# A change to a kernel

A Trainium2 kernel in raw Bass. Each change is traced through the code before it is run; then its result is given, and at the end why.

## The inputs

From the reference program:

~~~python
kernel_name = 'mk_adj_resnorm_d2_adj_r2_d7da6c'
~~~

The reference program's inputs, by name, type and shape:

~~~text
x: float32 [128, 64, 384]
adj: float32 [128, 64, 64]
L0_gnn_wq: float32 [384, 384]
L0_gnn_bq: float32 [384]
L0_gnn_wk: float32 [384, 384]
L0_gnn_bk: float32 [384]
L0_gnn_wv: float32 [384, 384]
L0_gnn_bv: float32 [384]
L0_gnn_wo: float32 [384, 384]
L0_gnn_bo: float32 [384]
L0_gnn_w1: float32 [384, 1536]
L0_gnn_b1: float32 [1536]
L0_gnn_w2: float32 [1536, 384]
L0_gnn_b2: float32 [384]
L0_gnn_alpha1: float32 [384]
L0_gnn_gamma1: float32 [384]
L0_gnn_alpha2: float32 [384]
L0_gnn_gamma2: float32 [384]
L1_gnn_Wq: float32 [384, 384]
L1_gnn_Wk: float32 [384, 384]
L1_gnn_Wv: float32 [384, 384]
L1_gnn_bv: float32 [384]
L1_gnn_Wo: float32 [384, 384]
L1_gnn_bo: float32 [384]
~~~

## The kernel

This version passes the check below. Parts that the changes do not touch are left out, as marked.

~~~python
from contextlib import ExitStack
import concourse.bass as bass
from concourse import mybir
F32 = mybir.dt.float32
F32R = mybir.dt.float32r
ALU = mybir.AluOpType
ACT = mybir.ActivationFunctionType
AX_X = mybir.AxisListType.X
P = 128
GRAPHS, NODES, D = 128, 64, 384
TOKENS = GRAPHS * NODES
TILES = 2
GROUP = TILES * P
GB = GROUP // NODES
NG = TOKENS // GROUP
KT = D // P
H0, H1 = 8, 12
DH0, DH1 = D // H0, D // H1
F = 1536
FC = F // P
FP = FC // 2
RING = 3
EPS_RMS, EPS_LN = 1e-6, 1e-5
ROOT = float(D) ** -0.5
# ... lines 25 to 36 left out
def wait(eng, sem, value):
    if not isinstance(value, int) or value > 0:
        eng.wait_ge(sem, value)
def layer0(nc, x, xT, adj, w, w_next, x2, shared):
    VW = DH0 + 1
    VE = H0 // 2 * VW
    with ExitStack() as ctx:
        def sb(name, shape, dt=F32):
            return ctx.enter_context(nc.sbuf_tensor(name, shape, dt))
        def sem(name):
            return ctx.enter_context(nc.semaphore(name))
        bank = [ctx.enter_context(nc.psum_tensor(f"a_bank{i}", [P, 512], F32)) for i in range(8)]
        A, B, ACC = bank[0:3], bank[3:6], bank[6:8]
        wide = {"wq": D, "wk": D, "wv": 2 * VE, "wo": D, "w1": F, "w2": D}
        tall = {n: FC if n == "w2" else KT for n in wide}
        W = {n: [sb(f"a_{n}_{s}", [P, tall[n], wide[n]], F32R) for s in ("hi", "lo")] for n in ("w1", "w2")}
# ... lines 53 to 71 left out
        STAGE_AT = sum(n for name, n in sizes[:[name for name, _ in sizes].index("q")])
# ... lines 73 to 98 left out
        qk_mm, v_mm, s_mm, pt_mm, pv_mm, ct_mm, o_mm, x1t_mm, f1_mm, f2_mm = (
            sem(n) for n in ("qk_mm", "v_mm", "s_mm", "pt_mm", "pv_mm", "ct_mm", "o_mm", "x1t_mm", "f1_mm", "f2_mm"))
        w_hi, xt_hi, q_done, x1t_hi, silu_done, hid_hi, exp_done, pt_done, ctxt_hi, sq1_done, sq2_done, sq3_done = (
            sem(n) for n in ("w_hi", "xt_hi", "q_done", "x1t_hi", "silu_done", "hid_hi", "exp_done", "pt_done",
                             "ctxt_hi", "sq1_done", "sq2_done", "sq3_done"))
        w_lo, kbias_set, xt_lo, k_done, x1t_lo, v_done, hid_lo, biased, maxed, shifted, rden_done, ctx_done = (
            sem(n) for n in ("w_lo", "kbias_set", "xt_lo", "k_done", "x1t_lo", "v_done", "hid_lo", "biased", "maxed",
                             "shifted", "rden_done", "ctx_done"))
        ctxt_lo, y1_done, x1_scaled, y2_done, z_scaled, z_done, mean_done, x2_done = (
# ... lines 108 to 113 left out
        SLOT = KT * 2 * shared["VE1"]
# ... lines 115 to 125 left out
        def stage(piece):
            return work[:, STAGE_AT + piece[6] * SLOT:STAGE_AT + piece[6] * SLOT + KT * piece[5]]
# ... lines 128 to 139 left out
        def pieces_of(piece):
            return 16 * (2 * KT if piece[0] == "wv" else 1)
        def halves(piece, s):
            return piece[2][s][:, :, 0:piece[5]]
        def part(i, s):
            name, _, t, c, n = second[i]
            return W[name][s][:, t, c:c + n]
        SECOND = (range(0, 8), range(8, 16), range(16, len(second)))
        N_CONST = 7 + len(rows) + 4
        block = ctx.enter_context(nc.Block())
        @block.sync
        def _(sp):
            def load_xt(g):
                wait(sp, xt_lo, g)
                for k in range(KT):
                    sp.dma_start(xt_raw[:, k * GROUP:(k + 1) * GROUP], xT[k, g]).then_inc(xt_loaded, 16)
            def load_adj(g):
                wait(sp, biased, TILES * g)
                sp.dma_start(adj_in[:], adj[g]).then_inc(adj_loaded, 16)
            def load_x(g):
                wait(sp, y1_done, TILES * g)
                sp.dma_start(x_bo, x[g]).then_inc(x_loaded, 16)
# ... lines 162 to 171 left out
            def store(g):
                sp.wait_ge(x2_done, TILES * (g + 1))
                sp.dma_start(x2[g], z).then_inc(x2_stored, 16)
# ... lines 175 to 203 left out
            def load_third():
                sp.wait_ge(third_set, 1)
                for i, piece in enumerate(third):
                    load_piece(sp, piece, third_loaded[i], DH1)
            def step(g, att=True, ffn=True, late=True, more=True):
                if att:
                    if more:
                        load_xt(g + 1)
                    if not ffn:
                        load_second(SECOND[0])
                    for t in range(TILES):
                        swap_v(g, t)
                    if not ffn:
                        load_second(range(SECOND[1][0], len(second)))
                    if more:
                        load_adj(g + 1)
                elif ffn:
                    load_third()
                if late:
                    store(g - 2)
                if ffn:
                    load_res(g - 1)
                if att and more:
                    load_x(g + 1)
# ... lines 228 to 234 left out
            sp.wait_ge(x2_stored, 16 * NG)
        @block.tensor
        def _(pe):
            def mm3(out, lhs, rhs, first, last):
                for n, (a, b) in enumerate(((0, 0), (1, 0), (0, 1))):
                    r = pe.matmul(out, lhs[a], rhs[b], start=first and n == 0, stop=last and n == 2)
                return r
            def qk(g):
                wait(pe, xt_lo, g + 1)
                for u in range(3):
                    if isinstance(g, int) and g == 0:
                        pe.wait_ge(w_lo, 1 if u == 0 else 2)
                    if isinstance(g, int) and g == 1:
                        pe.wait_ge(*((q_done, u + 1) if u < 2 else (k_done, 1)))
                    elif not isinstance(g, int) or g > 1:
                        pe.wait_ge(silu_done, FP * (g - 1) - 2 + u)
                    for s in range(2):
                        m = 2 * u + s
                        n, m = ("wq", m) if m < KT else ("wk", m - KT)
                        for k in range(KT):
                            r = mm3(A[u][:, s * GROUP:(s + 1) * GROUP],
                                    [W[n][j][:, k, m * P:(m + 1) * P] for j in range(2)],
                                    [xt[j][:, k, :] for j in range(2)], k == 0, k == KT - 1)
                    r.then_inc(qk_mm, 1)
            def values(g, t, ffn):
                if isinstance(g, int) and g == 0:
                    pe.wait_ge(w_lo, 3)
                if t == 0:
                    wait(pe, ctxt_lo, TILES * g)
                elif ffn:
                    pe.wait_ge(x1t_lo, TILES * (g - 1) + 1)
                out = B[2 if t == 0 else 0]
                for k in range(KT):
                    r = mm3(out[:, 0:2 * VE], [xt[j][:, k, t * P:(t + 1) * P] for j in range(2)],
                            [W["wv"][j][:, k, :] for j in range(2)], k == 0, k == KT - 1)
                r.then_inc(v_mm, 1)
            def scores(g, t, ffn):
                if t == 0:
                    pe.wait_ge(q_done, 2 * (g + 1))
                    pe.wait_ge(k_done, g + 1)
                    if ffn:
                        pe.wait_ge(x1t_lo, TILES * g)
                else:
                    pe.wait_ge(v_done, TILES * g + 1)
                out = B[1 + t]
                for k in range(KT):
                    b0, b1_, h = SPAN0[k]
                    for s in range(2):
                        n = TILES * t + s
                        r = pe.matmul(out[64 * s:64 * s + 64, h * NODES:(h + b1_ - b0) * NODES],
                                      q[:, k, n * NODES:(n + 1) * NODES],
                                      k_blocks[:, n, b0:b1_, :].rearrange("p b n -> p (b n)"),
                                      start=k == 0, stop=k == KT - 1, skip_group_check=True)
                r.then_inc(s_mm, 1)
            def turn_p(g, t):
                if t == 1:
                    pe.wait_ge(biased, TILES * (g + 1))
                if isinstance(g, int) and g == 0:
                    pe.wait_ge(const_loaded, 16 * N_CONST)
                pe.wait_ge(exp_done, TILES * g + t + 1)
                if t == 0:
                    pe.wait_ge(v_done, TILES * g + 2)
                for h in range(H0 // 2):
                    r = pe.transpose(B[2 * t][:, h * P:(h + 1) * P], prob[:, t, h * P:(h + 1) * P], ident[:])
                r.then_inc(pt_mm, 1)
            def pv(g, t):
                pe.wait_ge(pt_done, TILES * g + t + 1)
                if t == 1:
                    pe.wait_ge(pt_done, TILES * g + 1)
                pe.wait_ge(v_swapped[t], 32 * (g + 1))
                pe.wait_ge(v_kept, TILES * g + t + 1)
                if t == 0:
                    pe.wait_ge(biased, TILES * g + 1)
                out = B[1 - t]
                for h in range(H0 // 2):
                    for s in range(2):
                        n = TILES * t + s
                        vv = v_pairs[:, n, :].rearrange("p (r h c) -> p h r c", r=2, h=H0 // 2)[:, h]
                        r = pe.matmul(out[64 * s:64 * s + 64, h * 2 * VW:(h + 1) * 2 * VW].rearrange("p (r c) -> p r c", r=2),
                                      pt[:, t, h * P + 64 * s:h * P + 64 * s + 64], vv, start=True, stop=True,
                                      skip_group_check=True)
                r.then_inc(pv_mm, 1)
            def turn_ctx(g, t):
                pe.wait_ge(ctx_done, TILES * g + t + 1)
                if t == 1:
                    pe.wait_ge(pt_done, TILES * g + 2)
                for k in range(KT):
                    r = pe.transpose(B[1 + t][:, k * P:(k + 1) * P], ctxt[:, t, k * P:(k + 1) * P], ident[:])
                r.then_inc(ct_mm, 1)
            def attn_out(g, t):
                if isinstance(g, int) and g == 0:
                    pe.wait_ge(w_lo, 4)
                pe.wait_ge(ctxt_lo, TILES * g + t + 1)
                if t == 0:
                    pe.wait_ge(ctx_done, TILES * g + 2)
                for k in range(KT):
                    r = mm3(B[t][:, 0:D], [ctx_t[j][:, t, k * P:(k + 1) * P] for j in range(2)],
                            [W["wo"][j][:, k, :] for j in range(2)], k == 0, k == KT - 1)
                r.then_inc(o_mm, 1)
            def turn_x1(f, t):
                pe.wait_ge(x1_done, TILES * f + t + 1)
                for k in range(KT):
                    r = pe.transpose(B[t][:, k * P:(k + 1) * P], x1[:, t, k * P:(k + 1) * P], ident[:])
                r.then_inc(x1t_mm, 1)
            def ffn1(f, p, att):
                if isinstance(f, int) and f == 0 and p == 0:
                    pe.wait_ge(second_lo, len(second))
                if p == 0:
                    pe.wait_ge(x1t_lo, TILES * (f + 1))
                if p < 3 and att:
                    pe.wait_ge(*((q_done, 2 * (f + 1) + p + 1) if p < 2 else (k_done, f + 2)))
                else:
                    pe.wait_ge(silu_done, FP * f + p - 2)
                for s in range(2):
                    m = 2 * p + s
                    for k in range(KT):
                        r = mm3(A[p % 3][:, s * GROUP:(s + 1) * GROUP],
                                [W["w1"][j][:, k, m * P:(m + 1) * P] for j in range(2)],
                                [x1_t[j][:, k, :] for j in range(2)], k == 0, k == KT - 1)
                r.then_inc(f1_mm, 1)
            def ffn2(f, p):
                pe.wait_ge(hid_lo, FP * f + p + 1)
                if p == 0:
                    wait(pe, y2_done, TILES * f)
# ... lines 359 to 365 left out
            def step(g, att=True, ffn=True, more=True):
                f = g - 1
                if att:
                    qk(g)
                if ffn:
                    for t in range(TILES):
                        turn_x1(f, t)
                if att:
                    for t in range(TILES):
                        values(g, t, ffn)
                if ffn:
                    ffn1(f, 0, att)
                    ffn1(f, 1, att)
                if att:
                    for t in range(TILES):
                        scores(g, t, ffn)
                if ffn:
                    ffn2(f, 0)
                    ffn1(f, 2, att)
                    ffn2(f, 1)
                    ffn1(f, 3, att)
                if att:
                    for t in range(TILES):
                        turn_p(g, t)
                if ffn:
                    ffn2(f, 2)
                if att:
                    for t in range(TILES):
                        pv(g, t)
                if ffn:
                    ffn1(f, 4, att)
                    ffn2(f, 3)
                if att:
                    for t in range(TILES):
                        turn_ctx(g, t)
                if ffn:
                    ffn1(f, 5, att)
                    ffn2(f, 4)
                if att:
                    for t in range(TILES):
                        attn_out(g, t)
                if ffn:
                    ffn2(f, 5)
# ... lines 409 to 415 left out
        def _(act):
            def high(piece, loaded, done):
                act.wait_ge(loaded, pieces_of(piece))
                act.activation(halves(piece, 0), stage(piece).rearrange("p (k c) -> p k c", k=KT), ACT.Copy).then_inc(done, 1)
            def second_high(i):
                act.wait_ge(second_loaded[i % len(spare)], 16 * (i // len(spare) + 1))
                act.activation(part(i, 0), spare[i % len(spare)][:, 0:second[i][4]], ACT.Copy).then_inc(second_hi, 1)
            def split_x(g):
                act.wait_ge(xt_loaded, 16 * KT * (g + 1))
                wait(act, v_mm, TILES * g)
                act.activation(xt[0][:].rearrange("p k n -> p (k n)"), xt_raw, ACT.Copy).then_inc(xt_hi, 1)
            def take_q(g):
                wait(act, s_mm, TILES * g)
                act.wait_ge(qk_mm, 3 * g + 1)
                for m in range(2):
                    r = act.activation(q[:, m, :], A[0][:, m * GROUP:(m + 1) * GROUP], ACT.Identity, bias=bq[:, m:m + 1])
                r.then_inc(q_done, 1)
                act.wait_ge(qk_mm, 3 * g + 2)
                act.activation(q[:, 2, :], A[1][:, 0:GROUP], ACT.Identity, bias=bq[:, 2:3])
                for b in range(*SPAN0[0][:2]):
                    r = act.activation(k_blocks[:, :, b, :], A[1][:, GROUP:2 * GROUP].rearrange("p (g n) -> p g n", g=GB),
                                       ACT.Identity, bias=kbias[:, b:b + 1], scale=mask[:, b:b + 1])
                r.then_inc(q_done, 1)
            def keep_v(g, t):
                a, b = TILES * t, TILES * t + 1
                act.wait_ge(v_done, TILES * g + t + 1)
                act.activation(v_pairs[0:64, a, 0:VE], v_nat[0:64, t, 0:VE], ACT.Copy)
                act.activation(v_pairs[64:P, b, VE:2 * VE], v_nat[64:P, t, VE:2 * VE], ACT.Copy).then_inc(v_kept, 1)
# ... lines 444 to 448 left out
            def hidden(f, p):
# ... lines 450 to 458 left out
                act.activation(hid[0][:, p % RING, :], silu[:, p % 2, :], ACT.Copy).then_inc(hid_hi, 1)
            def exp(g, t):
                act.wait_ge(shifted, TILES * g + t + 1)
                act.activation(prob[:, t, :], prob[:, t, :], ACT.Exp).then_inc(exp_done, 1)
            def take_pt(g, t):
                act.wait_ge(pt_mm, TILES * g + t + 1)
                wait(act, pv_mm, TILES * (g - 1) + t + 1)
                act.activation(pt[:, t, :], B[2 * t][:, :], ACT.Copy).then_inc(pt_done, 1)
            def ctxt_high(g, t):
                act.wait_ge(ct_mm, TILES * g + t + 1)
                wait(act, o_mm, TILES * (g - 1) + t + 1)
                act.activation(ctx_t[0][:, t, :], B[1 + t][:, 0:D], ACT.Copy).then_inc(ctxt_hi, 1)
            def square(src, done, out, result, n, t, junk, bias=0.0):
                act.wait_ge(done, n)
                act.activation(junk, src[:, t, :], ACT.Square, bias=bias, scale=ROOT, accum_out=out[:, t:t + 1]).then_inc(result, 1)
# ... lines 474 to 480 left out
            def step(g, att=True, ffn=True, late=True, more=True):
                f, e = g - 1, g - 2
                fresh = att and not ffn
                if att:
                    take_q(g)
                if ffn:
                    for t in range(TILES):
                        x1t_high(f, t)
                if late:
                    for t in range(TILES):
                        square(z, mean_done, ssq3, sq3_done, 2 * (e + 1), t, ctxt[:, t, :], bias=nmean_c[:, t:t + 1])
                if ffn:
                    hidden(f, 0)
                if att:
                    for t in range(TILES):
                        keep_v(g, t)
                if ffn:
                    hidden(f, 1)
                if fresh:
                    for i in SECOND[0]:
                        second_high(i)
                if att:
                    for t in range(TILES):
                        exp(g, t)
                if ffn:
                    hidden(f, 2)
                if att:
                    for t in range(TILES):
                        take_pt(g, t)
                if ffn:
                    hidden(f, 3)
                    hidden(f, 4)
                if att and more:
                    split_x(g + 1)
                if fresh:
                    for i in SECOND[1]:
                        second_high(i)
                if att:
                    for t in range(TILES):
                        ctxt_high(g, t)
                if ffn:
                    hidden(f, 5)
                if fresh:
                    for i in SECOND[2]:
                        second_high(i)
                if att:
                    for t in range(TILES):
                        square(x1, y1_done, ssq1, sq1_done, TILES * g + t + 1, t, ctxt[:, t, :])
                elif ffn:
                    for i in range(4):
                        high(third[i], third_loaded[i], third_hi)
                if ffn:
                    for t in range(TILES):
                        square(z, y2_done, ssq2, sq2_done, TILES * f + t + 1, t, silu[:, t, 0:D])
# ... lines 535 to 542 left out
        def _(dve):
# ... lines 544 to 546 left out
            def low(piece, hi, count, done):
                dve.wait_ge(hi, count)
                dve.tensor_tensor(halves(piece, 1), stage(piece).rearrange("p (k c) -> p k c", k=KT),
                                  halves(piece, 0).bitcast(F32), ALU.subtract).then_inc(done, 1)
            def split_second(i):
                dve.wait_ge(second_hi, i + 1)
                dve.tensor_tensor(part(i, 1), spare[i % len(spare)][:, 0:second[i][4]], part(i, 0).bitcast(F32),
                                  ALU.subtract).then_inc(second_lo, 1)
            def split_x(g):
                dve.wait_ge(xt_hi, g + 1)
                dve.tensor_tensor(xt[1][:].rearrange("p k n -> p (k n)"), xt_raw,
                                  xt[0][:].bitcast(F32).rearrange("p k n -> p (k n)"), ALU.subtract).then_inc(xt_lo, 1)
            def take_k(g):
                dve.wait_ge(qk_mm, 3 * g + 3)
                wait(dve, s_mm, TILES * g)
                for k in (1, 2):
                    for b in range(*SPAN0[k][:2]):
                        r = dve.tensor_scalar(k_blocks[:, :, b, :],
                                              A[2][:, (k - 1) * GROUP:k * GROUP].rearrange("p (g n) -> p g n", g=GB),
                                              bk[:, k:k + 1], mask[:, b:b + 1], ALU.add, ALU.mult)
                r.then_inc(k_done, 1)
            def x1t_low(f, t):
                dve.wait_ge(x1t_hi, TILES * f + t + 1)
                hi, lo = (x1_t[j][:, :, t * P:(t + 1) * P] for j in range(2))
                dve.tensor_tensor(lo, B[t][:, 0:D].rearrange("p (k n) -> p k n", k=KT), hi.bitcast(F32),
                                  ALU.subtract).then_inc(x1t_lo, 1)
            def take_v(g, t):
                dve.wait_ge(v_mm, TILES * g + t + 1)
                wait(dve, v_swapped[t], 32 * g)
                wait(dve, v_kept, TILES * (g - 1) + t + 1)
                wait(dve, pv_mm, TILES * (g - 1) + t + 1)
                dve.tensor_tensor(v_nat[:, t, :], B[2 if t == 0 else 0][:, 0:2 * VE],
                                  bv[:].rearrange("p r h c -> p (r h c)"), ALU.add).then_inc(v_done, 1)
            def hidden_low(f, p):
                dve.wait_ge(hid_hi, FP * f + p + 1)
                dve.tensor_tensor(hid[1][:, p % RING, :], silu[:, p % 2, :], hid[0][:, p % RING, :].bitcast(F32),
                                  ALU.subtract).then_inc(hid_lo, 1)
            def soften(g, t):
                s = prob[:, t, :].rearrange("p (h n) -> p h n", h=H0)
                dve.wait_ge(s_mm, TILES * g + t + 1)
                if t == 0:
                    dve.wait_ge(adj_loaded, 16 * (g + 1))
                wait(dve, pt_mm, TILES * (g - 1) + t + 1)
                dve.scalar_tensor_tensor(out=s, in0=B[1 + t][:, :].rearrange("p (h n) -> p h n", h=H0), scalar=SCALE0,
                                         in1=adj_in[:, t, :].unsqueeze(1).broadcast_to([P, H0, NODES]),
                                         op0=ALU.mult, op1=ALU.add).then_inc(biased, 1)
                dve.wait_ge(biased, TILES * g + t + 1)
                dve.tensor_reduce(smax[:, t, :], s, AX_X, ALU.max).then_inc(maxed, 1)
                dve.wait_ge(maxed, TILES * g + t + 1)
                dve.tensor_tensor(s, s, smax[:, t, :].unsqueeze(2).broadcast_to([P, H0, NODES]),
                                  ALU.subtract).then_inc(shifted, 1)
            def take_ctx(g, t):
                o = B[1 - t][:, 0:2 * VE].rearrange("p (h c) -> p h c", c=VW)
                dve.wait_ge(pv_mm, TILES * g + t + 1)
                dve.reciprocal(rden[:, t, :], o[:, :, DH0]).then_inc(rden_done, 1)
                dve.wait_ge(rden_done, TILES * g + t + 1)
                wait(dve, ct_mm, TILES * (g - 1) + t + 1)
                dve.tensor_tensor(ctxt[:, t, :].rearrange("p (h c) -> p h c", h=H0), o[:, :, 0:DH0],
                                  rden[:, t, :].unsqueeze(2).broadcast_to([P, H0, DH0]), ALU.mult).then_inc(ctx_done, 1)
            def ctxt_low(g, t):
                dve.wait_ge(ctxt_hi, TILES * g + t + 1)
                dve.tensor_tensor(ctx_t[1][:, t, :], B[1 + t][:, 0:D], ctx_t[0][:, t, :].bitcast(F32),
                                  ALU.subtract).then_inc(ctxt_lo, 1)
# ... lines 610 to 616 left out
            def scale_x1(g, t):
                dve.wait_ge(rstd1_done, g + 1)
                dve.scalar_tensor_tensor(out=x1[:, t, :], in0=x1[:, t, :], scalar=rstd1[:, t:t + 1], in1=rows["alpha1"][:],
                                         op0=ALU.mult, op1=ALU.mult).then_inc(x1_scaled, 1)
# ... lines 621 to 655 left out
            def step(g, att=True, ffn=True, late=True, more=True):
                f, e = g - 1, g - 2
                fresh = att and not ffn
                if ffn:
                    for t in range(TILES):
                        x1t_low(f, t)
                if att:
                    take_k(g)
                    for t in range(TILES):
                        take_v(g, t)
                elif ffn:
                    dve.wait_ge(o_mm, TILES * NG)
                    dve.memset(stage(third[2]), 0.0).then_inc(third_set, 1)
                if late:
                    layer_norm(e)
                if ffn:
                    hidden_low(f, 0)
                    hidden_low(f, 1)
                if fresh:
                    for i in SECOND[0]:
                        split_second(i)
                if att:
                    for t in range(TILES):
                        soften(g, t)
                if ffn:
                    hidden_low(f, 2)
                if ffn:
                    hidden_low(f, 3)
                if att:
                    for t in range(TILES):
                        take_ctx(g, t)
                if ffn:
                    hidden_low(f, 4)
                if att and more:
                    split_x(g + 1)
                if fresh:
                    for i in SECOND[1]:
                        split_second(i)
                if att:
                    for t in range(TILES):
                        ctxt_low(g, t)
                if ffn:
                    hidden_low(f, 5)
                if fresh:
                    for i in SECOND[2]:
                        split_second(i)
                if att:
                    for t in range(TILES):
                        take_y1(g, t)
                    for t in range(TILES):
                        scale_x1(g, t)
                elif ffn:
                    for i in range(4):
                        low(third[i], third_hi, i + 1, third_lo)
                if ffn:
                    for t in range(TILES):
                        take_y2(f, t)
                    rms_norm(f)
# ... lines 714 to 727 left out
            def add_row(tensor, row, t):
                return pool.tensor_tensor(tensor[:, t, :], tensor[:, t, :], rows[row][:], ALU.add)
# ... lines 730 to 744 left out
            def step(g, att=True, ffn=True, late=True, more=True):
                f, e = g - 1, g - 2
                if late:
                    root(e, ssq3, sq3_done, ms3, ms3_done, eps_ln, rstd3, rstd3_done)
                if ffn:
                    bias_res(f)
                if att:
                    bias_x(g)
                if att:
                    root(g, ssq1, sq1_done, ms1, ms1_done, eps_rms, rstd1, rstd1_done)
                    for t in range(TILES):
                        pool.wait_ge(x1_scaled, TILES * g + t + 1)
                        add_row(x1, "gamma1", t).then_inc(x1_done, 1)
                if ffn:
                    root(f, ssq2, sq2_done, ms2, ms2_done, eps_rms, rstd2, rstd2_done)
                if att:
                    for t in range(TILES):
                        pool.wait_ge(x1_done, TILES * g + t + 1)
                        wait(pool, y2_done, TILES * (g - 1) + t + 1)
                        pool.tensor_tensor(x1_b2[:, t, :], x1[:, t, :], rows["b2"][:], ALU.add).then_inc(x1b2_done, 1)
# ... lines 765 to 771 left out
def layer1(nc, x2, adj, out, shared):
    VW = DH1 + 1
    VE = H1 // 2 * VW
    S = H1 * NODES
    with ExitStack() as ctx:
        def sb(name, shape, dt=F32):
            return ctx.enter_context(nc.sbuf_tensor(name, shape, dt))
        def sem(name):
            return ctx.enter_context(nc.semaphore(name))
        one = [ctx.enter_context(nc.psum_tensor(f"b_bank{i}", [P, 512], F32)) for i in range(4)]
        two = [ctx.enter_context(nc.psum_tensor(f"b_banks{i}", [P, 1024], F32)) for i in range(2)]
        W = {n: shared["W"][n.lower()] for n in ("Wq", "Wk", "Wv", "Wo")}
# ... lines 784 to 802 left out
        xt_mm, qk_mm, v_mm, s_mm, pt_mm, pv_mm, ct_mm, o_mm = (sem("b_" + n) for n in (
            "xt_mm", "qk_mm", "v_mm", "s_mm", "pt_mm", "pv_mm", "ct_mm", "o_mm"))
        xt_hi, q_done, exp_done, pt_done, ctxt_hi = (sem("b_" + n) for n in (
            "xt_hi", "q_done", "exp_done", "pt_done", "ctxt_hi"))
        xt_lo, k_done, v_done, biased, maxed, magnitude, rden_done, rden_masked, ctx_done, ctxt_lo = (
            sem("b_" + n) for n in ("xt_lo", "k_done", "v_done", "biased", "maxed", "magnitude", "rden_done",
                                    "rden_masked", "ctx_done", "ctxt_lo"))
        y_done, mean_done, out_done, sq_done = (sem("b_" + n) for n in ("y_done", "mean_done", "out_done", "sq_done"))
        half_set, bias_done, v_kept, shifted, var_done, rstd_done, res_done = (sem("b_" + n) for n in (
            "half_set", "bias_done", "v_kept", "shifted", "var_done", "rstd_done", "res_done"))
        block = ctx.enter_context(nc.Block())
        @block.sync
        def _(sp):
            def load_x(g):
                wait(sp, xt_mm, TILES * g)
                sp.dma_start(x_in[:], x2[g]).then_inc(x_loaded, 16)
            def load_res(g):
                wait(sp, y_done, TILES * g)
                sp.dma_start(res[:], x2[g]).then_inc(res_loaded, 16)
            def load_adj(g):
                wait(sp, bias_done, g)
                sp.dma_start(adj_in[:], adj[g]).then_inc(adj_loaded, 16)
            def swap_v(g, t):
                a, b = TILES * t, TILES * t + 1
                sp.wait_ge(v_done, TILES * g + t + 1)
                sp.dma_start(v_pairs[64:P, a, VE:2 * VE], v_nat[0:64, t, VE:2 * VE]).then_inc(v_swapped[t], 16)
                sp.dma_start(v_pairs[0:64, b, 0:VE], v_nat[64:P, t, 0:VE]).then_inc(v_swapped[t], 16)
            def store(g):
                sp.wait_ge(out_done, TILES * (g + 1))
                sp.dma_start(out[g], y[:]).then_inc(out_stored, 16)
            load_x(0)
            load_adj(0)
            def step(g, front=True, back=True, late=True, more=True):
                if front and more:
                    load_x(g + 1)
                if late:
                    store(g - 2)
                if back:
                    load_res(g - 1)
                if front:
                    for t in range(TILES):
                        swap_v(g, t)
                    if more:
                        load_adj(g + 1)
            step(0, back=False, late=False)
            step(1, late=False)
            with sp.Fori(2, NG - 1) as g:
                step(g)
            step(NG - 1, more=False)
            step(NG, front=False)
            step(NG + 1, front=False, back=False)
            sp.wait_ge(out_stored, 16 * NG)
        @block.tensor
        def _(pe):
            def mm3(out, lhs, rhs, first, last):
                for n, (a, b) in enumerate(((0, 0), (1, 0), (0, 1))):
                    r = pe.matmul(out, lhs[a], rhs[b], start=first and n == 0, stop=last and n == 2)
                return r
            def turn_x(g, t):
                pe.wait_ge(x_loaded, 16 * (g + 1))
                wait(pe, k_done, g)
                for k in range(KT):
                    r = pe.transpose(one[1 + t][:, k * P:(k + 1) * P], x_in[:, t, k * P:(k + 1) * P], ident[:])
                r.then_inc(xt_mm, 1)
            def qk(g):
                pe.wait_ge(xt_lo, TILES * (g + 1))
                wait(pe, ctxt_lo, TILES * (g - 1))
                for u in range(3):
                    for s in range(2):
                        m = 2 * u + s
                        n, m = ("Wq", m) if m < KT else ("Wk", m - KT)
                        for k in range(KT):
                            r = mm3(one[u][:, s * GROUP:(s + 1) * GROUP],
                                    [W[n][j][:, k, m * P:(m + 1) * P] for j in range(2)],
                                    [xt[j][:, k, :] for j in range(2)], k == 0, k == KT - 1)
                    r.then_inc(qk_mm, 1)
            def values(g, t):
                if t == 0:
                    wait(pe, y_done, TILES * (g - 1))
                else:
                    pe.wait_ge(q_done, 2 * g + 1)
                out = one[3 if t == 0 else 0]
                for k in range(KT):
                    r = mm3(out[:, 0:2 * VE], [xt[j][:, k, t * P:(t + 1) * P] for j in range(2)],
                            [W["Wv"][j][:, k, :] for j in range(2)], k == 0, k == KT - 1)
                r.then_inc(v_mm, 1)
            def scores(g, t, back):
                pe.wait_ge(q_done, 2 * (g + 1))
                pe.wait_ge(k_done, g + 1)
                if back:
                    pe.wait_ge(pt_done, TILES * (g - 1) + t + 1)
                for k in range(KT):
                    b0, b1_, h = SPAN1[k]
                    for s in range(2):
                        n = TILES * t + s
                        r = pe.matmul(two[t][64 * s:64 * s + 64, h * NODES:(h + b1_ - b0) * NODES],
                                      q[:, k, n * NODES:(n + 1) * NODES],
                                      k_blocks[:, n, b0:b1_, :].rearrange("p b n -> p (b n)"),
                                      start=True, stop=True, skip_group_check=True)
                r.then_inc(s_mm, 1)
            def turn_p(g, t):
                pe.wait_ge(exp_done, TILES * g + t + 1)
                if t == 0:
                    wait(pe, y_done, TILES * g)
                for h in range(H1 // 2):
                    r = pe.transpose(two[t][:, h * P:(h + 1) * P], prob[:, t, h * P:(h + 1) * P], ident[:])
                r.then_inc(pt_mm, 1)
            def pv(g, t, front):
                pe.wait_ge(pt_done, TILES * g + t + 1)
                pe.wait_ge(v_swapped[t], 32 * (g + 1))
                pe.wait_ge(v_kept, TILES * g + t + 1)
                if front:
                    pe.wait_ge(*((q_done, 2 * (g + 2)) if t == 0 else (k_done, g + 2)))
                for s in range(2):
                    for h in range(H1 // 2):
                        n = TILES * t + s
                        vv = v_pairs[:, n, :].rearrange("p (r h c) -> p h r c", r=2, h=H1 // 2)[:, h]
                        r = pe.matmul(one[1 + t][64 * s:64 * s + 64, h * 2 * VW:(h + 1) * 2 * VW].rearrange("p (r c) -> p r c", r=2),
                                      pt[:, t, h * P + 64 * s:h * P + 64 * s + 64], vv, start=True, stop=True,
                                      skip_group_check=True)
                r.then_inc(pv_mm, 1)
            def turn_ctx(g, t, front):
                pe.wait_ge(ctx_done, TILES * g + t + 1)
                if front:
                    pe.wait_ge(v_done, TILES * (g + 1) + t + 1)
                for k in range(KT):
                    r = pe.transpose(one[3 if t == 0 else 0][:, k * P:(k + 1) * P], ctxt[:, t, k * P:(k + 1) * P], ident[:])
                r.then_inc(ct_mm, 1)
            def attn_out(g, t, front):
                pe.wait_ge(ctxt_lo, TILES * g + t + 1)
                if t == 1 and front:
                    pe.wait_ge(biased, TILES * (g + 1) + 1)
                o = one[3] if t == 0 else two[0]
                for k in range(KT):
                    r = mm3(o[:, 0:D], [ctx_t[j][:, t, k * P:(k + 1) * P] for j in range(2)],
                            [W["Wo"][j][:, k, :] for j in range(2)], k == 0, k == KT - 1)
                r.then_inc(o_mm, 1)
            for t in range(TILES):
                turn_x(0, t)
            def step(g, front=True, back=True, more=True):
                b = g - 1
                if front:
                    qk(g)
                if back:
                    for t in range(TILES):
                        turn_p(b, t)
                for t in range(TILES):
                    if front:
                        values(g, t)
                    if back:
                        pv(b, t, front)
                for t in range(TILES):
                    if back:
                        turn_ctx(b, t, front)
                    if front:
                        scores(g, t, back)
                if front and more:
                    for t in range(TILES):
                        if back:
                            pe.wait_ge(ctx_done, TILES * b + t + 1)
                        turn_x(g + 1, t)
                if back:
                    for t in range(TILES):
                        attn_out(b, t, front)
            step(0, back=False)
            step(1)
            with pe.Fori(2, NG - 1) as g:
                step(g)
            step(NG - 1, more=False)
            step(NG, front=False)
        @block.scalar
        def _(act):
            act.wait_ge(pairs_zeroed, 1)
            def xt_high(g, t):
                act.wait_ge(xt_mm, TILES * g + t + 1)
                wait(act, v_mm, TILES * g)
                act.activation(xt[0][:, :, t * P:(t + 1) * P], one[1 + t][:, 0:D].rearrange("p (k n) -> p k n", k=KT),
                               ACT.Copy).then_inc(xt_hi, 1)
            def take_q(g):
                wait(act, s_mm, TILES * g)
                act.wait_ge(qk_mm, 3 * g + 1)
                act.activation(q[:, 0:2, :].rearrange("p k n -> p (k n)"), one[0][:], ACT.Copy).then_inc(q_done, 1)
                act.wait_ge(qk_mm, 3 * g + 2)
                act.activation(q[:, 2, :], one[1][:, 0:GROUP], ACT.Copy)
                for b in range(*SPAN1[0][:2]):
                    r = act.activation(k_blocks[:, :, b, :], one[1][:, GROUP:2 * GROUP].rearrange("p (g n) -> p g n", g=GB),
                                       ACT.Copy, scale=mask[:, b:b + 1])
                r.then_inc(q_done, 1)
            def keep_v(g, t):
                a, b = TILES * t, TILES * t + 1
                act.wait_ge(v_done, TILES * g + t + 1)
                act.activation(v_pairs[0:64, a, 0:VE], v_nat[0:64, t, 0:VE], ACT.Copy)
                act.activation(v_pairs[64:P, b, VE:2 * VE], v_nat[64:P, t, VE:2 * VE], ACT.Copy).then_inc(v_kept, 1)
            def exp(g, t):
                act.wait_ge(shifted, TILES * g + t + 1)
                act.activation(prob[:, t, :], prob[:, t, :], ACT.Exp).then_inc(exp_done, 1)
            def take_pt(g, t):
                act.wait_ge(pt_mm, TILES * g + t + 1)
                wait(act, pv_mm, TILES * (g - 1) + t + 1)
                act.activation(pt[:, t, :], two[t][:, 0:S], ACT.Copy).then_inc(pt_done, 1)
            def ctxt_high(g, t):
                act.wait_ge(ct_mm, TILES * g + t + 1)
                wait(act, o_mm, TILES * (g - 1) + t + 1)
                act.activation(ctx_t[0][:, t, :], one[3 if t == 0 else 0][:, 0:D], ACT.Copy).then_inc(ctxt_hi, 1)
            def square(g, t):
                act.wait_ge(mean_done, 2 * (g + 1))
                act.activation(ctxt[:, t, :], y[:, t, :], ACT.Square, bias=nmean_c[:, t:t + 1], scale=ROOT,
                               accum_out=ssq[:, t:t + 1]).then_inc(sq_done, 1)
            for t in range(TILES):
                xt_high(0, t)
            def step(g, front=True, back=True, more=True):
                b = g - 1
                if back:
                    exp(b, 1)
                if front:
                    take_q(g)
                if back:
                    for t in range(TILES):
                        take_pt(b, t)
                if front:
                    for t in range(TILES):
                        keep_v(g, t)
                if back:
                    for t in range(TILES):
                        ctxt_high(b, t)
                if front and more:
                    for t in range(TILES):
                        xt_high(g + 1, t)
                if front:
                    exp(g, 0)
                if back:
                    for t in range(TILES):
                        square(b, t)
            step(0, back=False)
            step(1)
            with act.Fori(2, NG - 1) as g:
                step(g)
            step(NG - 1, more=False)
            step(NG, front=False)
        @block.vector
        def _(dve):
            dve.memset(v_pairs[:], 0.0).then_inc(pairs_zeroed, 1)
            def xt_low(g, t):
                dve.wait_ge(xt_hi, TILES * g + t + 1)
                hi, lo = (xt[j][:, :, t * P:(t + 1) * P] for j in range(2))
                dve.tensor_tensor(lo, one[1 + t][:, 0:D].rearrange("p (k n) -> p k n", k=KT), hi.bitcast(F32),
                                  ALU.subtract).then_inc(xt_lo, 1)
            def take_k(g):
                dve.wait_ge(qk_mm, 3 * g + 3)
                wait(dve, s_mm, TILES * g)
                for k in (1, 2):
                    for b in range(*SPAN1[k][:2]):
                        r = dve.tensor_scalar(k_blocks[:, :, b, :],
                                              one[2][:, (k - 1) * GROUP:k * GROUP].rearrange("p (g n) -> p g n", g=GB),
                                              mask[:, b:b + 1], None, ALU.mult)
                r.then_inc(k_done, 1)
            def take_v(g, t):
                dve.wait_ge(v_mm, TILES * g + t + 1)
                wait(dve, v_swapped[t], 32 * g)
                wait(dve, v_kept, TILES * (g - 1) + t + 1)
                wait(dve, pv_mm, TILES * (g - 1) + t + 1)
                dve.tensor_tensor(v_nat[:, t, :], one[3 if t == 0 else 0][:, 0:2 * VE],
                                  bv[:].rearrange("p r h c -> p (r h c)"), ALU.add).then_inc(v_done, 1)
            def soften(g, t):
                s = prob[:, t, :].rearrange("p (h n) -> p h n", h=H1)
                dve.wait_ge(s_mm, TILES * g + t + 1)
                if t == 0:
                    dve.wait_ge(bias_done, g + 1)
                wait(dve, pt_mm, TILES * (g - 1) + t + 1)
                dve.scalar_tensor_tensor(out=s, in0=two[t][:, 0:S].rearrange("p (h n) -> p h n", h=H1), scalar=SCALE1,
                                         in1=bias[:, t, :].unsqueeze(1).broadcast_to([P, H1, NODES]),
                                         op0=ALU.mult, op1=ALU.add).then_inc(biased, 1)
                dve.wait_ge(biased, TILES * g + t + 1)
                dve.tensor_reduce(smax[:, t, :], s, AX_X, ALU.max).then_inc(maxed, 1)
                wait(dve, rden_masked, TILES * (g - 1) + t + 1)
                dve.tensor_reduce(samax[:, t, :], s, AX_X, ALU.max, apply_absolute_value=True).then_inc(magnitude, 1)
            def take_ctx(g, t):
                o = one[1 + t][:, 0:2 * VE].rearrange("p (h c) -> p h c", c=VW)
                dve.wait_ge(pv_mm, TILES * g + t + 1)
                dve.reciprocal(rden[:, t, :], o[:, :, DH1]).then_inc(rden_done, 1)
                dve.wait_ge(rden_done, TILES * g + t + 1)
                dve.wait_ge(magnitude, TILES * g + t + 1)
                dve.scalar_tensor_tensor(out=rden[:, t, :], in0=samax[:, t, :], scalar=0.0, in1=rden[:, t, :],
                                         op0=ALU.is_gt, op1=ALU.mult).then_inc(rden_masked, 1)
                dve.wait_ge(rden_masked, TILES * g + t + 1)
                wait(dve, ct_mm, TILES * (g - 1) + t + 1)
                dve.tensor_tensor(ctxt[:, t, :].rearrange("p (h c) -> p h c", h=H1), o[:, :, 0:DH1],
                                  rden[:, t, :].unsqueeze(2).broadcast_to([P, H1, DH1]), ALU.mult).then_inc(ctx_done, 1)
            def ctxt_low(g, t):
                dve.wait_ge(ctxt_hi, TILES * g + t + 1)
                dve.tensor_tensor(ctx_t[1][:, t, :], one[3 if t == 0 else 0][:, 0:D], ctx_t[0][:, t, :].bitcast(F32),
                                  ALU.subtract).then_inc(ctxt_lo, 1)
            def finish(g):
                dve.wait_ge(res_done, g + 1)
                wait(dve, out_stored, 16 * g)
                for t in range(TILES):
                    dve.wait_ge(o_mm, TILES * g + t + 1)
                    o = one[3] if t == 0 else two[0]
                    dve.scalar_tensor_tensor(out=y[:, t, :], in0=o[:, 0:D], scalar=1.0, in1=res[:, t, :], op0=ALU.mult,
                                             op1=ALU.add, accum_out=ysum[:, t:t + 1]).then_inc(y_done, 1)
                dve.wait_ge(y_done, TILES * (g + 1))
                dve.tensor_scalar(nmean[:], ysum[:], -1.0 / D, None, ALU.mult).then_inc(mean_done, 1)
                dve.tensor_scalar(nmean_c[:], ysum[:], -ROOT / D, None, ALU.mult).then_inc(mean_done, 1)
            def norm(g):
                dve.wait_ge(rstd_done, g + 1)
                for t in range(TILES):
                    dve.tensor_scalar(y[:, t, :], y[:, t, :], nmean[:, t:t + 1], rstd[:, t:t + 1],
                                      ALU.add, ALU.mult).then_inc(out_done, 1)
            for t in range(TILES):
                xt_low(0, t)
            def step(g, front=True, back=True, late=True, more=True):
                b = g - 1
                if front:
                    take_k(g)
                if late:
                    norm(g - 2)
                for t in range(TILES):
                    if front:
                        take_v(g, t)
                    if back:
                        take_ctx(b, t)
                if back:
                    ctxt_low(b, 0)
                if front:
                    soften(g, 0)
                if back:
                    ctxt_low(b, 1)
                if front and more:
                    for t in range(TILES):
                        xt_low(g + 1, t)
                if front:
                    soften(g, 1)
                if back:
                    finish(b)
            step(0, back=False, late=False)
            step(1, late=False)
            with dve.Fori(2, NG - 1) as g:
                step(g)
            step(NG - 1, more=False)
            step(NG, front=False)
            step(NG + 1, front=False, back=False)
        @block.gpsimd
        def _(pool):
            pool.memset(half[:], -0.5).then_inc(half_set, 1)
            pool.memset(eps_ln[:], EPS_LN).then_inc(half_set, 1)
            pool.wait_ge(half_set, 2)
            def double_adj(g):
                pool.wait_ge(adj_loaded, 16 * (g + 1))
                wait(pool, biased, TILES * g)
                pool.tensor_tensor(bias[:], adj_in[:], adj_in[:], ALU.add).then_inc(bias_done, 1)
            def bias_res(g):
                pool.wait_ge(res_loaded, 16 * (g + 1))
                for t in range(TILES):
                    r = pool.tensor_tensor(res[:, t, :], res[:, t, :], bo[:], ALU.add)
                r.then_inc(res_done, 1)
            def shift(g, t):
                s = prob[:, t, :].rearrange("p (h n) -> p h n", h=H1)
                pool.wait_ge(maxed, TILES * g + t + 1)
                pool.wait_ge(magnitude, TILES * g + t + 1)
                pool.tensor_tensor(s, s, smax[:, t, :].unsqueeze(2).broadcast_to([P, H1, NODES]),
                                   ALU.subtract).then_inc(shifted, 1)
            def root(g):
                pool.wait_ge(sq_done, TILES * (g + 1))
                pool.tensor_tensor(var[:], ssq[:], eps_ln[:], ALU.add).then_inc(var_done, 1)
                pool.wait_ge(var_done, g + 1)
                pool.tensor_tensor(rstd[:], var[:], half[:], ALU.pow).then_inc(rstd_done, 1)
            def step(g, front=True, back=True, more=True):
                if front:
                    double_adj(g)
                if back:
                    bias_res(g - 1)
                if front:
                    for t in range(TILES):
                        shift(g, t)
                if back:
                    root(g - 1)
            step(0, back=False)
            step(1)
            with pool.Fori(2, NG - 1) as g:
                step(g)
            step(NG - 1, more=False)
            step(NG, front=False)
def program(nc, a, out):
    x2 = nc.dram_tensor("x2", (TOKENS, D), F32).ap()
    def groups(ap):
        return ap.rearrange("(g t p) d -> g p t d", t=TILES, p=P)
    xT = a["xT"].rearrange("(k p) (g n) -> k g p n", p=P, n=GROUP)
# ... lines 1190 to 1195 left out
    with ExitStack() as ctx:
        def sb(name, shape, dt=F32):
            return ctx.enter_context(nc.sbuf_tensor(name, shape, dt))
# ... lines 1199 to 1204 left out
def kernel(**inputs):
# ... lines 1206 to 1229 left out
    for name, value in host.items():
        arrays[f"in_{name}"] = value
        args[name] = nc.dram_tensor(f"in_{name}", value.shape, F32, kind="ExternalInput").ap()
    out = nc.dram_tensor("out", (TOKENS, D), F32, kind="ExternalOutput").ap()
# ... lines 1234 to 1237 left out
~~~

## The check

Each version is built for the chip and then run in the instruction-level simulator with its race detector on. The run must end, and the outputs must be finite and agree with the reference within bounds. A version can fail by a data race, a semaphore race, a deadlock, NaN or inf, wrong values, a read of memory that it has not written, or a refusal by the build. The simulator fills memory that was never written with NaN and refuses most reads of bytes that still belong to an earlier tile.

## Change 1, to the kernel above

~~~diff
--- before.py
+++ after.py
@@ -287,8 +287,6 @@
                                       start=k == 0, stop=k == KT - 1, skip_group_check=True)
                 r.then_inc(s_mm, 1)
             def turn_p(g, t):
-                if t == 1:
-                    pe.wait_ge(biased, TILES * (g + 1))
                 if isinstance(g, int) and g == 0:
                     pe.wait_ge(const_loaded, 16 * N_CONST)
                 pe.wait_ge(exp_done, TILES * g + t + 1)
@@ -299,8 +297,6 @@
                 r.then_inc(pt_mm, 1)
             def pv(g, t):
                 pe.wait_ge(pt_done, TILES * g + t + 1)
-                if t == 1:
-                    pe.wait_ge(pt_done, TILES * g + 1)
                 pe.wait_ge(v_swapped[t], 32 * (g + 1))
                 pe.wait_ge(v_kept, TILES * g + t + 1)
                 if t == 0:
@@ -860,6 +856,7 @@
                 return r
             def turn_x(g, t):
                 pe.wait_ge(x_loaded, 16 * (g + 1))
+                wait(pe, q_done, 2 * g)
                 wait(pe, k_done, g)
                 for k in range(KT):
                     r = pe.transpose(one[1 + t][:, k * P:(k + 1) * P], x_in[:, t, k * P:(k + 1) * P], ident[:])
@@ -946,21 +943,25 @@
                 if back:
                     for t in range(TILES):
                         turn_p(b, t)
-                for t in range(TILES):
-                    if front:
-                        values(g, t)
-                    if back:
+                if front:
+                    values(g, 0)
+                if back:
+                    for t in range(TILES):
                         pv(b, t, front)
-                for t in range(TILES):
-                    if back:
-                        turn_ctx(b, t, front)
-                    if front:
-                        scores(g, t, back)
+                if front:
+                    values(g, 1)
+                if back:
+                    turn_ctx(b, 0, front)
                 if front and more:
                     for t in range(TILES):
                         if back:
                             pe.wait_ge(ctx_done, TILES * b + t + 1)
                         turn_x(g + 1, t)
+                if back:
+                    turn_ctx(b, 1, front)
+                if front:
+                    for t in range(TILES):
+                        scores(g, t, back)
                 if back:
                     for t in range(TILES):
                         attn_out(b, t, front)
@@ -1012,8 +1013,6 @@
                 xt_high(0, t)
             def step(g, front=True, back=True, more=True):
                 b = g - 1
-                if back:
-                    exp(b, 1)
                 if front:
                     take_q(g)
                 if back:
@@ -1023,13 +1022,15 @@
                     for t in range(TILES):
                         keep_v(g, t)
                 if back:
-                    for t in range(TILES):
-                        ctxt_high(b, t)
+                    ctxt_high(b, 0)
                 if front and more:
                     for t in range(TILES):
                         xt_high(g + 1, t)
-                if front:
-                    exp(g, 0)
+                if back:
+                    ctxt_high(b, 1)
+                if front:
+                    for t in range(TILES):
+                        exp(g, t)
                 if back:
                     for t in range(TILES):
                         square(b, t)
@@ -1116,22 +1117,23 @@
                     take_k(g)
                 if late:
                     norm(g - 2)
-                for t in range(TILES):
-                    if front:
-                        take_v(g, t)
-                    if back:
+                if front:
+                    take_v(g, 0)
+                if back:
+                    for t in range(TILES):
                         take_ctx(b, t)
+                if front:
+                    take_v(g, 1)
                 if back:
                     ctxt_low(b, 0)
-                if front:
-                    soften(g, 0)
+                if front and more:
+                    for t in range(TILES):
+                        xt_low(g + 1, t)
                 if back:
                     ctxt_low(b, 1)
-                if front and more:
-                    for t in range(TILES):
-                        xt_low(g + 1, t)
-                if front:
-                    soften(g, 1)
+                if front:
+                    for t in range(TILES):
+                        soften(g, t)
                 if back:
                     finish(b)
             step(0, back=False, late=False)
~~~

### Trace

**Step 1. Hunks in order.**
- Layer 0 `turn_p`: the `biased` wait for t = 1 goes. Touches B[2].
- Layer 0 `pv`: the `pt_done >= 2g+1` wait for t = 1 goes. Touches B[0].
- Layer 1 `turn_x`: gains `wait(pe, q_done, 2 * g)`. Touches one[1], one[2].
- PE step, layer 1: `pv(b, 1)` moves ahead of `values(g, 1)`, so both `pv` now precede it. `turn_x(g+1)` goes between the two `turn_ctx`. `scores` come after.
- ACT step: `exp(b, 1)` leaves the head of the next step for this one, as `exp(g, 1)`. `xt_high(g+1)` goes between the two `ctxt_high`.
- DVE step: both `take_ctx` precede `take_v(g, 1)`. `xt_low(g+1)` goes between the two `ctxt_low`. Both `soften` follow.

**Step 2. Layer 0, B[2] in `turn_p(g, 1)`.** Could the transposes overwrite scores that `soften(g, 1)` still reads? `pe.wait_ge(exp_done, TILES * g + t + 1)` asks for 2g+2. `exp(g, 1)` waits for `shifted` 2g+2. The subtract that raises it is issued only after DVE passes `dve.wait_ge(biased, TILES * g + t + 1)`, also 2g+2. The removed wait was implied through completed increments.

**Step 3. Layer 0, B[0] in `pv(g, 1)`.** `take_pt(g, 0)` reads B[0]. The retained wait asks for `pt_done >= 2g+2`. Only the two `take_pt` calls per group add to it, so 2g+2 includes the t = 0 copy. For g = 0 that is value 2, covering value 1.

**Step 4. Layer 1, trip 0.** PE runs qk(0), values(0,0) into one[3], values(0,1) into one[0], turn_x(1,0) into one[1], turn_x(1,1) into one[2], then the scores. Does `turn_x(1,0)` overwrite q and k that ACT is still taking from one[1]? `scores` used to supply that order and now comes later. The added wait is `q_done >= 2`, raised by the last read in `take_q(0)`. `k_done >= 1` covers one[2].

The initial turn_x(0,t) skips both waits because their values are 0. ACT runs take_q, keep_v twice, xt_high(1) twice, exp(0,0), exp(0,1). DVE runs take_k, take_v twice, xt_low(1) twice, soften twice. Every producer is reachable.

**Step 5. Trip 1, skipped waits.** `values(1,0)` rewrites one[3] with `y_done` at 0, so that wait vanishes. Who orders `take_v(0,0)` before it? qk(1) waits for `xt_lo >= 4`. `xt_low(1,t)` waits for `xt_hi`, which ACT raises after `keep_v(0,1)` waited for `v_done >= 2`. The same chain protects one[0], read by `take_v(0,1)`, from qk(1).

**Step 6. Middle trip g = 5, b = 4, banks.**
- qk(5): `xt_lo >= 12` frees one[1] and one[2]; `ctxt_lo >= 8` frees one[0], last read by ctxt_low(3,1).
- values(5,0), one[3]: `y_done >= 8` means finish(3) has read it.
- pv(4,0), one[1]: `q_done >= 12`. pv(4,1), one[2]: `k_done >= 6`.
- values(5,1), one[0]: `q_done >= 11`, after ACT's one[0] copy.
- turn_ctx(4,0), one[3]: `v_done >= 11`.
- turn_x(6,0), one[1]: `ctx_done >= 9`. turn_x(6,1), one[2]: `ctx_done >= 10`. Both follow DVE's reads of pv.
- turn_ctx(4,1), one[0]: `v_done >= 12`.
- scores(5,t), two[t]: `pt_done >= 9 + t`.
- attn_out(4,0), one[3]: `ctxt_lo >= 9`. attn_out(4,1), two[0]: `ctxt_lo >= 10` and `biased >= 11`.
- Next trip, turn_p(5,0), two[0]: `y_done >= 10`.

The Trainium skill's PSUM page says reads against reads on a bank also collide. `xt_low` waits for `xt_hi`, and `ctxt_low` for `ctxt_hi`, so ACT and DVE never share those banks.

**Step 7. Does trip 5 form a wait cycle?** DVE's `take_v(5,0)` wants `pv_mm >= 9`. pv(4,0) needs `take_pt(4,0)`, after take_q(5) on ACT, and no later DVE work. pv(4,1) needs take_k(5), already ahead on DVE. `take_v(5,1)` needs `v_mm >= 12`; values(5,1) follows pv(4,1) and waits only for q.

ctxt_high(4,0) follows keep_v(5,1), whose `v_done >= 12` precedes ctxt_low(4,0) on DVE. turn_x(6,t) needs both ctx results, already ahead, and `x_loaded >= 112`. SP issues load_x(6) first in its step 5, after `xt_mm >= 12`.

xt_high(6,t) needs `v_mm >= 12`, issued before turn_x. turn_ctx(4,1) comes next, then ctxt_high and ctxt_low(4,1), then soften(5,0) with `s_mm >= 11`. PE issued those scores before attn_out(4,1), which waits on soften. No cycle appears.

**Step 8. `exp` moved early.** exp(5,1) needs `shifted >= 12`. Pool needs `maxed` and `magnitude` 12 from soften(5,1), and bias_res(4) before it. SP loads that residual after `y_done >= 8`, and norm(3) supplies its preceding store. Neither needs exp(5,1). finish(4) follows soften(5,1), needs `out_stored >= 64`, and SP's store(3) provides it. square(4) then follows. The body of layer 1's `bias_res` is printed and agrees.

**Step 9. Buffers under the moves.** `xt[0]` is overwritten by xt_high(6) after `v_mm >= 12`, later than qk(5) and both values on PE. `prob[:,1]` is rewritten by soften(6,1) only after `pt_mm >= 12`. keep_v(5,t) rewrites `v_pairs` after take_v saw `pv_mm >= 9 + t`.

`ctxt` doubles as junk for square(3). Could take_ctx(4,t) meet it? norm(3), earlier on DVE, waits `rstd_done >= 4`, which follows `sq_done >= 8`. In the other direction, square(4) waits for finish(4), which needs `o_mm >= 10`, after both context transposes.

**Step 10. Last trips.** NG = 32. Step 31 omits turn_x, xt_high and xt_low on PE, ACT and DVE alike. Step 32 runs no front work. pv(31,t) omits its front wait; one[1] and one[2] were released by the `ctx_done` waits in turn_ctx(30,t). turn_ctx(31,0) reuses one[3] after turn_p(31,0) waited for `y_done >= 62`; one[0] was released by `ctxt_lo >= 62` in attn_out(30,1). exp(31,1) already ran in step 31, so turn_p(31,1) sees `exp_done >= 64`.

**Step 11. Forecast.** No fault follows from the traced lines. The riskiest new access is `turn_x(g+1, 0)` into one[1] ahead of `scores`, sharpest in trip 0 where no `ctx_done` wait exists. The added `wait(pe, q_done, 2 * g)` closes it. Step 7 closes the deadlock question, and the two layer 0 waits removed were implied by retained ones. A pass is expected.

Verdict before the run: it passes the check (chance of passing: 93 in 100).

### Result

The version passed the check.

## Why change 1 passed

A near version failed with a data race:

~~~text
PsumBankConflict: PSUM bank conflict (core 0): PE WRITE(b_bank1) and the earlier Activation READ(b_bank1) both use PSUM bank 1, partitions 0-31, and nothing orders them: the earlier instruction is Activation instruction #1413 and engine PE is only synchronized with Activation instructions through #1408.
Prior Instruction I-3748 : ACT Activation out=[dt.float32@b_k_blocks_set+192:[[3072, 128], [768, 4], [1, 64]]] in=[dt.float32@b_bank1_set+256:[[512, 128], [1, 256]], 0, dt.float32@mask_l1_set+3:[[12, 128], [1, 1]], 0] func=ActivationFunctionType.Copy  update:S[b_q_done]++1
[cut]
~~~

From that version to this one:

~~~diff
--- before.py
+++ after.py
@@ -857,4 +857,5 @@
             def turn_x(g, t):
                 pe.wait_ge(x_loaded, 16 * (g + 1))
+                wait(pe, q_done, 2 * g)
                 wait(pe, k_done, g)
                 for k in range(KT):
~~~

The easiest place to break is bank `one[1]` in trip 0. The change issues `turn_x(g + 1, t)` before `scores`. In the kernel before the change, `scores(g, t, back)` came first, and its `pe.wait_ge(q_done, 2 * (g + 1))` ordered PE behind all of `take_q(g)`. In later trips `pv(b, 0, front)` still makes that wait, but trip 0 has no back half. Before `turn_x(1, 0)`, `values(0, 1)` asks only for `q_done >= 1`.

`wait(pe, q_done, 2 * g)` in `turn_x` closes this. For g = 1 it asks for 2, which is raised by the last ACT read of `one[1]`.

The near version lacks only that line. Its message names a PE write of `b_bank1` against the ACT read at +256 that writes `k_blocks` with mask column 3. PE is synchronized only through #1408, short of #1413, which carries `update:S[b_q_done]++1`. That fits an order that stopped at the first `q_done` increment. The PE instruction is cut, so `turn_x(1, 0)` is the likely writer.

The deciding rule, from the message: accesses by two engines to one PSUM bank and the same partitions must be ordered. The Trainium skill's PSUM page agrees by bank × quadrant. `k_done` does not help here, because DVE raises it after reading `one[2]`.

The trace in hindsight. The forecast was right. Step 4 decided it: in trip 0 the moved `turn_x(1, 0)` meets the reads of `take_q(0)`, and `q_done >= 2` orders them. Step 11 named the same access and line. The recount agrees, among others, on `ctxt_lo >= 8`, `x_loaded >= 112`, `out_stored >= 64` and `exp_done >= 64`. No step leaned on left-out lines; `bias_res` of layer 1 is printed. The pass settles in the simulator the doubts about a cycle in step 7, the earlier `exp` in step 8 and the two removed layer 0 waits in steps 2 and 3. It settles nothing about a chip, which was not run.

To carry over. When a PE write to a PSUM bank is moved ahead of another PE call, list the waits that call made and check, above all in the first trip where optional halves are absent, that a wait still covers the last read of the bank.
